# A change to a kernel

A Trainium2 kernel in raw Bass. Each change is traced through the code before it is run; then its result is given, and at the end why.

## The inputs

From the reference program:

~~~python
kernel_name = 'mk_sandwich_d2_jaxref_r8_d471f6'
~~~

The reference program's inputs, by name, type and shape:

~~~text
L0_attn_x: float32 [2, 1024, 128]
L0_attn_Wq: float32 [128, 128]
L0_attn_Wk: float32 [128, 128]
L0_attn_Wv: float32 [128, 128]
L0_attn_Wproj: float32 [128, 128]
L0_attn_bproj: float32 [128]
L0_attn_Wpre: float32 [128, 128]
L0_attn_bpre: float32 [128]
L0_attn_pi: float32 [1]
L0_ffn_router_weight: float32 [8, 128]
L0_ffn_ff_pre_act_weight: float32 [8, 512, 128]
L0_ffn_gate_weight: float32 [8, 512, 128]
L0_ffn_ff_post_act_weight: float32 [8, 128, 512]
L1_attn_Wq: float32 [128, 128]
L1_attn_Wk: float32 [32, 128]
L1_attn_Wv: float32 [32, 128]
L1_attn_Wo: float32 [128, 128]
L1_attn_E: float32 [255, 8]
L1_ffn_fc1_A: float32 [32, 128, 64]
L1_ffn_fc1_B: float32 [32, 64, 512]
L1_ffn_fc2_A: float32 [32, 512, 64]
L1_ffn_fc2_B: float32 [32, 64, 128]
L1_ffn_fc1_logits: float32 [32]
L1_ffn_fc2_logits: float32 [32]
~~~

## The kernel

This version passes the check below. Parts that the changes do not touch are left out, as marked.

~~~python
from contextlib import ExitStack, contextmanager
import concourse.bass as bass
from concourse import mybir
from concourse.alu_op_type import AluOpType as ALU
P = 128
B, N, C = 2, 1024, 128
TOK = B * N
NT = TOK // P
QT_N = N // P
H, DH = 16, 8
SPLIT = 3
KR = SPLIT * SPLIT * DH
# ... lines 13 to 15 left out
CH = 512
# ... lines 17 to 24 left out
REL = 3 * P
# ... lines 26 to 36 left out
class Chain:
    def __init__(self, eng, sem):
        self.eng, self.sem, self.n = eng, sem, 0
    def __call__(self, ins):
        self.n += 1
        ins.then_inc(self.sem, 1)
        self.eng.wait_ge(self.sem, self.n)
class Phase:
    def __init__(self, nc, tag):
        self.nc, self.tag, self.ctx, self.sems = nc, tag, ExitStack(), []
    def sb(self, name, shape, dt=F32):
        return self.ctx.enter_context(self.nc.sbuf_tensor(f"{self.tag}_{name}", shape, dt))
    def pb(self, name, shape, dt=F32):
        return self.ctx.enter_context(self.nc.psum_tensor(f"{self.tag}_{name}", shape, dt))
    def sem(self, name):
        s = self.nc.alloc_semaphore(f"{self.tag}_{name}")
        self.sems.append(s)
        return s
@contextmanager
def phase(nc, tag):
    ph = Phase(nc, tag)
# ... lines 58 to 63 left out
def layer_norm(nc, tag, src, dst=None, add_to=None):
    with phase(nc, tag) as ph:
# ... lines 66 to 68 left out
        s_var, s_std, s_own = ph.sem("var"), ph.sem("std"), ph.sem("own")
# ... lines 70 to 92 left out
def query_rows(eng, QT, qd, j, hs):
    src = qd.rearrange("i (d h) n -> (i d) (h n)", d=DH)[:, hs.start * N:hs.stop * N]
    return eng.dma_start(QT[j * SPLIT * DH:(j + 1) * SPLIT * DH, hs, :].rearrange("p h n -> p (h n)"), src)
def key_rows(eng, KT, kd, j, i, vs, nv):
    src = kd[j, 0:nv * DH, :].rearrange("(d v) n -> d (v n)", d=DH)[:, vs.start * N:vs.stop * N]
    r = (j * SPLIT + i) * DH
    return eng.dma_start(KT[r:r + DH, vs, :].rearrange("p v n -> p (v n)"), src)
def project(nc, tag, b, xn, wq, wk, wv, QT, KT, V, idf, qd, kd, s_near, s_rest, scale, far=None, pre=None, logits=None,
# ... lines 101 to 105 left out
    HN = N // 2
    with phase(nc, tag) as ph:
        xT = ph.sb("xT", [P, N])
        qp, kp = parts or (ph.sb("qp", [P, SPLIT, N], BF16), ph.sb("kp", [P, SPLIT, N], BF16))
        qparts, kparts = [qp[:, i, :] for i in range(SPLIT)], [kp[:, i, :] for i in range(SPLIT)]
        rq, rk = ph.sb("rq", [P, 2, HN]), ph.sb("rk", [P, 2, HN])
        psT = ph.pb("psT", [P, 2, HN])
# ... lines 113 to 115 left out
        (s_t, s_xT, s_q, s_k, s_v, s_pm, s_pre, s_l, s_even, s_odd, s_one) = (
            ph.sem(n) for n in "t xT q k v pm pre l even odd one".split())
        s_qhi, s_qr, s_qmid, s_qlo, s_khi, s_kr, s_kmid, s_klo = (ph.sem(n) for n in "qhi qr qmid qlo khi kr kmid klo".split())
        s_qd, s_kd = (s_parts, s_parts) if s_parts else (ph.sem("qd"), ph.sem("kd"))
        half = lambda c: slice(c * HN, (c + 1) * HN)
        with nc.Block() as block:
            @block.tensor
            def _(pe):
                for n in range(QT_N):
                    last = nc.tensor.transpose(psT[:, n // 4, (n % 4) * P:(n % 4 + 1) * P], xn[:, b * QT_N + n, :], idf[:])
# ... lines 126 to 131 left out
                if pre:
                    for c in range(2):
                        nc.tensor.matmul(psT[:, c, :], pre[0][:], xT[:, half(c)], start=True, stop=True).then_inc(s_pm, 1)
# ... lines 135 to 138 left out
                if pre:
                    negpi, L = logits
                    pe.wait_ge(s_pre, 2)
                    for t in range(QT_N):
                        for c in range(2):
                            if t:
                                pe.wait_ge(s_odd if c else s_even, t)
                            nc.tensor.matmul(psT[:, c, :], pre[2][:, t * P:(t + 1) * P], pre[2][:, half(c)], start=True, stop=True).then_inc(s_l, 1)
            @block.scalar
            def _(act):
                a = nc.scalar.activation
                for c in range(2):
                    act.wait_ge(s_t, c + 1)
                    a(xT[:, half(c)], psT[:, c, :], ACT.Copy).then_inc(s_xT, 1)
                for c in range(2):
                    act.wait_ge(s_q, c + 1)
                    a(qparts[0][:, half(c)], psQ[:, c, :], ACT.Copy, scale=scale).then_inc(s_qhi, 1)
                    act.wait_ge(s_k, c + 1)
                    if far is None:
                        a(kparts[0][0:kr, half(c)], psK[0:kr, c, :], ACT.Copy).then_inc(s_khi, 1)
# ... lines 159 to 161 left out
                    a(qparts[1][:, half(c)], rq[:, c, :], ACT.Copy).then_inc(s_qmid, 1)
                    act.wait_ge(s_kr, c + 1)
                    a(kparts[1][0:kr, half(c)], rk[0:kr, c, :], ACT.Copy).then_inc(s_kmid, 1)
                if pre:
                    for c in range(2):
                        act.wait_ge(s_pm, c + 1)
                        a(pre[2][:, half(c)], psT[:, c, :], ACT.Silu, bias=pre[1][:, 0:1]).then_inc(s_pre, 1)
                    negpi, L = logits
                    for t in range(QT_N):
                        act.wait_ge(s_l, 2 * t + 1)
                        a(L[:, t, 0:HN], psT[:, 0, :], ACT.Copy, scale=negpi[:, 0:1]).then_inc(s_even, 1)
            @block.vector
            def _(dve):
# ... lines 175 to 192 left out
                if pre:
                    negpi, L = logits
                    for t in range(QT_N):
                        dve.wait_ge(s_l, 2 * t + 2)
                        v.tensor_scalar(L[:, t, HN:N], psT[:, 1, :], negpi[:, 0:1], None, ALU.mult).then_inc(s_odd, 1)
# ... lines 198 to 202 left out
            def _(sp):
                def q_rows(i, hs, done):
                    query_rows(sp, QT, qd, i, hs).then_inc(done, 16)
                def k_rows(j, vs, done):
                    for i in range(SPLIT):
                        key_rows(sp, KT, kd, j, i, vs, nv).then_inc(done, 16)
                if earlier:
                    for j in range(SPLIT):
                        query_rows(sp, earlier[0], earlier[2], j, near[1]).then_inc(s_rest, 16)
                        for i in range(SPLIT):
# ... lines 213 to 218 left out
                if s_near:
                    sp.wait_ge(s_qd, 16 * SPLIT)
                    for i in range(SPLIT):
                        q_rows(i, near[0], s_near)
                    sp.wait_ge(s_kd, 16 * SPLIT)
                    for i in range(SPLIT):
                        k_rows(i, knear[0], s_near)
                if far is None:
                    for i in range(SPLIT):
                        q_rows(i, near[1], s_rest)
                        k_rows(i, knear[1], s_rest)
def attend_quads(nc, tag, b, QT, KT, V, L, attn, con, s_near, s_rest):
    QUADS, J, GRP = H // 4, 4, 4
    NTILE = QT_N * J
    W = DH + 1
    idf, fold = con["idf"], con["fold4"]
    with phase(nc, tag) as ph:
# ... lines 236 to 240 left out
        Os = ph.sb("Os", [P, GRP * P])
        rz = ph.sb("rz", [P, GRP, J])
        psS = ph.pb("psS", [P, 2, N])
        psT = ph.pb("psT", [P, 2, N // 2])
        psO = ph.pb("psO", [P, GRP * P])
        psF = ph.pb("psF", [P, GRP, P])
        (s_s, s_z, s_sub, s_t, s_exp, s_pv, s_vh, s_os, s_f, s_rz, s_div, s_clear) = (
            ph.sem(n) for n in "s z sub t exp pv vh os f rz div clear".split())
        with nc.Block() as block:
            @block.tensor
            def _(pe):
                def scores(hq, i, v):
# ... lines 253 to 258 left out
                    last.then_inc(s_s, 1)
                def values(hq, qt, first):
                    g = hq * QT_N + qt
                    pe.wait_ge(s_exp, (g + 1) * J * 2)
                    if qt == 0:
                        pe.wait_ge(s_vh, hq + 1)
                    if qt == GRP or (qt == 0 and not first):
                        pe.wait_ge(s_os, hq * 2 + qt // GRP)
                    for kt in range(QT_N):
                        for j in range(J):
                            last = nc.tensor.matmul(psO[32 * j:32 * j + 32, (qt % GRP) * P:(qt % GRP + 1) * P], Vh[:, kt, j, :],
                                                    Pt[:, qt % 2, j, kt * P:(kt + 1) * P], start=kt == 0, stop=kt == QT_N - 1)
                    last.then_inc(s_pv, 1)
                def to_rows(hq, o, first=False):
                    pe.wait_ge(s_os, hq * 2 + (o + 1))
                    if not first:
                        pe.wait_ge(s_div, hq * 2 + o)
                    for t in range(GRP):
                        last = nc.tensor.matmul(psF[:, t, 0:J * W], Os[:, t * P:(t + 1) * P], fold[:], start=True, stop=True)
                    last.then_inc(s_f, 1)
                def quad(hq, first=False, final=False):
                    for i in range(NTILE):
                        u = hq * NTILE + i
                        qt, j = i // J, i % J
                        pe.wait_ge(s_sub, u + 1)
                        for half in range(2):
                            if not (first and i == 0):
                                pe.wait_ge(s_exp, u * 2 + (half - 1))
                            for k in range(4):
                                kt = half * 4 + k
                                last = nc.tensor.transpose(psT[:, half, k * P:(k + 1) * P], Z[:, j, kt * P:(kt + 1) * P], idf[:])
# ... lines 290 to 292 left out
                        elif not final:
                            if first and i + 3 == NTILE:
                                pe.wait_ge(s_rest, 16 * (SPLIT + SPLIT * SPLIT))
# ... lines 296 to 304 left out
                pe.wait_ge(s_near, 16 * (SPLIT + SPLIT * SPLIT))
# ... lines 306 to 314 left out
            def _(dve):
                def divide(hq, o):
                    dve.wait_ge(s_f, hq * 2 + (o + 1))
                    rows = psF[:, :, 0:J * W].rearrange("p t (j d) -> p t j d", d=W)
                    nc.vector.reciprocal(rz[:], rows[:, :, :, DH]).then_inc(s_rz, 1)
                    dve.wait_ge(s_rz, hq * 2 + (o + 1))
                    out = attn[:, b * QT_N + o * GRP:b * QT_N + (o + 1) * GRP, bass.ts(hq, J * DH)]
                    nc.vector.tensor_tensor(out.rearrange("p t (j d) -> p t j d", d=DH), rows[:, :, :, 0:DH],
                                            spread(rz[:].unsqueeze(3), [P, GRP, J, DH]), ALU.mult).then_inc(s_div, 1)
                def quad(hq, first=False):
                    for i in range(NTILE):
                        u = hq * NTILE + i
                        qt, j = i // J, i % J
                        dve.wait_ge(s_s, u + 1)
# ... lines 329 to 331 left out
                        if qt == 5 and j == 3:
                            divide(hq, 0)
                        if qt == 1 and j == 3 and not first:
                            divide(hq - 1, 1)
                quad(0, first=True)
                with dve.Fori(1, QUADS) as hq:
                    quad(hq)
                divide(QUADS - 1, 1)
            @block.gpsimd
            def _(pool):
                nc.gpsimd.memset(Vh[:], 0.0).then_inc(s_clear, 1)
                pool.wait_ge(s_clear, 1)
                def quad(hq, first=False):
                    for i in range(NTILE):
                        j = i % J
                        pool.wait_ge(s_z, hq * NTILE + (i + 1))
                        nc.gpsimd.tensor_tensor(touch[:, 2, j:j + 1], m[:, j:j + 1], m[:, j:j + 1], ALU.add)
                        nc.gpsimd.tensor_scalar(Z[:, j, :], Z[:, j, :], -1.0, m[:, j:j + 1], ALU.mult, ALU.add).then_inc(s_sub, 1)
                        if i == 4:
                            if not first:
                                pool.wait_ge(s_pv, hq * QT_N)
                                nc.gpsimd.tensor_tensor(touch[:, 1, 0:1], Vh[:, 0, 0, 31:32], Vh[:, 0, 0, 31:32], ALU.add)
                            nc.gpsimd.tensor_copy(Vh[:, :, :, 0:W], V[:, :, bass.ds(hq * J, J), :]).then_inc(s_vh, 1)
                quad(0, first=True)
                with pool.Fori(1, QUADS) as hq:
                    quad(hq)
            @block.scalar
            def _(act):
                def copy_out(hq, o, first=False):
                    act.wait_ge(s_pv, hq * QT_N + (o + 1) * GRP)
                    if not first:
                        act.wait_ge(s_f, hq * 2 + o)
                    nc.scalar.activation(Os[:], psO[:], ACT.Copy).then_inc(s_os, 1)
                def quad(hq, first=False):
                    for i in range(NTILE):
                        u = hq * NTILE + i
                        qt, j = i // J, i % J
                        if qt == 5 and j == 0:
                            copy_out(hq, 0, first)
                        if qt == 1 and j == 0 and not first:
                            copy_out(hq - 1, 1)
                        if j == 0 and not (first and qt < 2):
                            act.wait_ge(s_pv, hq * QT_N + (qt - 1))
                        for half in range(2):
                            act.wait_ge(s_t, u * 2 + (half + 1))
                            nc.scalar.activation(Pt[:, qt % 2, j, half * (N // 2):(half + 1) * (N // 2)], psT[:, half, :], ACT.Exp).then_inc(s_exp, 1)
                quad(0, first=True)
                with act.Fori(1, QUADS) as hq:
                    quad(hq)
                copy_out(QUADS - 1, 1)
def attend_direct(nc, tag, QT, KT, V, attn, con, EBT, scratch, qd, kd, s_near, s_rest, s_parts):
    PB, J, GRP = (H // 4) * QT_N, 4, 4
    GROUPS = B * PB
    NQ, NK = SPLIT * H // J, SPLIT * SPLIT
    TILES = GROUPS * J
    W, BW, KM = DH + 1, 3 * P, KR + SPLIT
    ZR, AR, PR, RR = 3, 8, 6, 3
    idf, idb, fold = con["idf"], con["idb"], con["fold4"]
    lo = lambda qt: max(qt - 1, 0) * P
    hi = lambda qt: min(qt + 2, QT_N) * P
    band = lambda qt: [kt for kt in range(QT_N) if lo(qt) <= kt * P < hi(qt)]
    off = lambda qt: [kt for kt in range(QT_N) if kt not in band(qt)]
    order = lambda qt: band(qt) + off(qt)
    unit_item = lambda G, i: G * 13 + i + i // 2 + (1 if i >= 4 else 0)
    rel_item = lambda G, j: G * 13 + (2, 5, 9, 12)[j]
    extra_item = lambda G: G * 13 + 6
    def pieces(qt):
        found, at = [], 0
        for var, k0, k1 in ((1, lo(qt), N), (0, 0, lo(qt))):
            while k0 < k1:
                width = min(k1 - k0, 512 - at % 512)
                found.append((var, k0, width, at))
                k0, at = k0 + width, at + width
        return found
    with phase(nc, tag) as ph:
        rows = ph.sb("rows", [P, 4, REL])
        A = ph.sb("A", [P, AR, BW])
        Zb = ph.sb("Zb", [P, ZR, J, BW])
        mm = ph.sb("mm", [P, AR, 2])
        m = ph.sb("m", [P, ZR, J])
        neg = ph.sb("neg", [P, ZR, J])
        left = ph.sb("left", [P, J])
        mp = ph.sb("mp", [P, ZR, SPLIT, J], BF16)
        mr = ph.sb("mr", [P, 2, P], BF16)
        Pt = ph.sb("Pt", [P, PR, J * P])
# ... lines 417 to 427 stand in the diff
        s_one, s_load = ph.sem("one"), ph.sem("load")
        with nc.Block() as block:
            @block.tensor
            def _(pe):
                held = {}
                def take(n, user):
                    kind, count = held.get(n % RR, ("", 0))
                    held[n % RR] = user
                    if kind == "unit":
                        pe.wait_ge(s_exp, count)
                    if kind == "rel":
                        pe.wait_ge(s_rows, count)
                    if kind == "extra":
                        G = count
# ... lines 442 to 448 stand in the diff
                    if u == 0:
                        pe.wait_ge(s_near, 16 * (SPLIT + SPLIT * SPLIT))
                    if G == QT_N and j == 0:
                        pe.wait_ge(s_rest, 16 * (SPLIT + SPLIT * SPLIT))
                    if G == PB and j == 0:
                        pe.wait_ge(s_load, 16 * (NQ + NK))
                    out = take(rel_item(G - 3, j), ("rel", u + 1))
                    nc.tensor.matmul(out[:, 0:REL], QT[0:KR, b, hq * J + j, qt * P:(qt + 1) * P], EBT[0:KR, 0:REL], start=True, stop=True).then_inc(s_rel, 1)
                def scores(G, j, part):
                    u, b, hq, qt = G * J + j, G // PB, G % PB // QT_N, G % QT_N
                    if part == 0 and u >= 2:
                        pe.wait_ge(s_h, u - 1)
                    var, k0, width, at = pieces(qt)[part]
                    ins = nc.tensor.matmul(psS[:, u % 2, at:at + width], QT[0:KR, b, hq * J + j, qt * P:(qt + 1) * P],
                                           KT[0:KR, b, hq * 2 + var, k0:k0 + width], start=True, stop=True)
                    if part == len(pieces(qt)) - 1:
                        ins.then_inc(s_s, 1)
                def unit(G, i, ahead):
                    b, hq, qt = G // PB, G % PB // QT_N, G % QT_N
                    kt = order(qt)[i]
                    out = take(unit_item(G, i), ("unit", G * 8 + i + 1))
                    if kt in band(qt):
                        if i == 0:
                            pe.wait_ge(s_sub, (G + 1) * J)
                        for j in range(J):
                            last = nc.tensor.transpose(out[:, j * P:(j + 1) * P], Zb[:, G % ZR, j, kt * P - lo(qt):(kt + 1) * P - lo(qt)], idf[:])
                            if j == J - 1:
                                last.then_inc(s_u, 1)
                            if j < len(ahead):
                                scores(G + 2, i // 2, ahead[j])
                        return
                    if kt == off(qt)[0]:
                        pe.wait_ge(s_md[G % 2], 48 * (G // 2 + 1))
                    var = 0 if kt * P < lo(qt) else 1
                    nc.tensor.matmul(out, KT[0:KM, b, hq * 2 + var, kt * P:(kt + 1) * P],
                                     QT[0:KM, b, hq * J:(hq + 1) * J, qt * P:(qt + 1) * P], start=True, stop=True).then_inc(s_u, 1)
                    for part in ahead:
                        scores(G + 2, i // 2, part)
                def values(G, i):
                    b, hq, qt = G // PB, G % PB // QT_N, G % QT_N
                    q = G * 8 + i
                    if q == 0:
                        pe.wait_ge(s_vh, B * GKV)
                    if i == 0 and G and G % GRP == 0:
                        pe.wait_ge(s_os, G // GRP)
                    pe.wait_ge(s_exp, q + 1)
                    for j in range(J):
                        last = nc.tensor.matmul(psO[32 * j:32 * j + 32, (qt % GRP) * P:(qt % GRP + 1) * P], Vh[:, b, order(qt)[i], hq, :],
                                                Pt[:, q % PR, j * P:(j + 1) * P], start=i == 0, stop=i == QT_N - 1)
                    last.then_inc(s_pv, 1)
                def turn_max(G, out):
                    pe.wait_ge(s_mp, G + 1)
                    nc.tensor.transpose(out[0:SPLIT * J, 0:P // 2].bitcast(BF16), mp[:, G % ZR].rearrange("p s j -> p (s j)"), idb[:]).then_inc(s_mt, 1)
                def to_rows(c, out):
                    pe.wait_ge(s_os, c + 1)
                    for t in range(GRP):
                        last = nc.tensor.matmul(out[:, 256 + t * 64:256 + t * 64 + J * W], Os[:, t * P:(t + 1) * P], fold[:], start=True, stop=True)
                    last.then_inc(s_f, 1)
                for G in range(-3, GROUPS):
                    for i in range(QT_N):
                        ahead = []
                        if 0 <= G + 2 < GROUPS:
                            n = len(pieces((G + 2) % QT_N))
                            ahead = list(range((n + 1) // 2)) if i % 2 == 0 else list(range((n + 1) // 2, n))
                        if G >= 0:
                            unit(G, i, ahead)
                        else:
                            for part in ahead:
                                scores(G + 2, i // 2, part)
                        if i % 2:
                            if G + 3 < GROUPS:
                                relative(G + 3, i // 2)
                            if i == 1 and G >= 1:
                                values(G - 1, 6)
                                values(G - 1, 7)
                            if i > 1 and G >= 0:
                                values(G, i - 3)
                                values(G, i - 2)
                        if i == 3 and G >= -1:
                            out = take(extra_item(G), ("extra", G))
                            if G % 4 == 1 and G > 4:
                                to_rows(G // 4 - 1, out)
                            if G + 1 < GROUPS:
                                turn_max(G + 1, out)
                values(GROUPS - 1, 6)
                values(GROUPS - 1, 7)
                to_rows(GROUPS // GRP - 1, take(extra_item(GROUPS), ("extra", GROUPS)))
            @block.vector
            def _(dve):
                v = nc.vector
                def tile(G, j):
                    u, qt = G * J + j, G % QT_N
                    width = hi(qt) - lo(qt)
                    dve.wait_ge(s_bias[u % AR], 16 * (u // AR + 1))
                    if G >= ZR and j == 0:
                        dve.wait_ge(s_u, (G - ZR) * 8 + len(band((G - ZR) % QT_N)))
                    dve.wait_ge(s_s, u + 1)
                    v.reduce_max(mm[:, u % AR, 1:2], psS[:, u % 2, width:N], AX)
                    v.tensor_tensor_reduce(out=Zb[:, G % ZR, j, 0:width], in0=psS[:, u % 2, 0:width], in1=A[:, u % AR, 0:width], scale=1.0,
                                           scalar=-3e38, op0=ALU.add, op1=ALU.max, accum_out=mm[:, u % AR, 0:1]).then_inc(s_h, 1)
                def group_max(G):
                    dve.wait_ge(s_h, (G + 1) * J)
                    if G >= ZR:
# ... lines 552 to 570 stand in the diff
                    out = attn[:, b * QT_N + o * GRP:b * QT_N + (o + 1) * GRP, hq * J * DH:(hq + 1) * J * DH]
                    v.tensor_tensor(out.rearrange("p t (j d) -> p t j d", d=DH), got[:, :, :, 0:DH],
                                    spread(rz[:].unsqueeze(3), [P, GRP, J, DH]), ALU.mult).then_inc(s_div, 1)
                for G in range(-2, GROUPS):
                    for j in range(J):
                        if G + 2 < GROUPS:
                            tile(G + 2, j)
                            if j == J - 1:
# ... lines 579 to 591 stand in the diff
                own = Chain(pool, s_small)
                g.memset(Vh[:], 0.0).then_inc(s_clear, 1)
                pool.wait_ge(s_clear, 1)
                for b in range(B):
                    for k in range(GKV):
                        g.tensor_copy(Vh[:, b, :, k, 0:W], V[:, b, :, k, :]).then_inc(s_vh, 1)
                for G in range(GROUPS):
                    qt, z = G % QT_N, G % ZR
                    pool.wait_ge(s_m, G + 1)
                    if G >= ZR:
                        pool.wait_ge(s_mt, G - ZR + 1)
                    own(g.tensor_scalar(neg[:, z, :], m[:, z, :], -1.0, None, ALU.mult))
                    own(g.tensor_copy(mp[:, z, 0, :], neg[:, z, :]))
                    own(g.tensor_tensor(left[:], neg[:, z, :], mp[:, z, 0, :], ALU.subtract))
                    own(g.tensor_copy(mp[:, z, 1, :], left[:]))
                    own(g.tensor_tensor(left[:], left[:], mp[:, z, 1, :], ALU.subtract))
                    g.tensor_copy(mp[:, z, 2, :], left[:]).then_inc(s_mp, 1)
                    pool.wait_ge(s_mp, G + 1)
                    for j in range(J):
                        zb = Zb[:, z, j, 0:hi(qt) - lo(qt)]
                        g.tensor_scalar(zb, zb, 1.0, neg[:, z, j:j + 1], ALU.mult, ALU.add).then_inc(s_sub, 1)
            @block.scalar
            def _(act):
                def gather(G, j):
                    u = G * J + j
                    act.wait_ge(s_rel, u + 1)
# ... lines 618 to 623 stand in the diff
                            q = G * 8 + i
                            act.wait_ge(s_u, q + 1)
                            if q >= PR:
                                act.wait_ge(s_pv, q - PR + 1)
# ... lines 628 to 633 stand in the diff
                             spread(con["ones"][0:SPLIT, :].unsqueeze(1), [SPLIT, B * 2 * GKV * QT_N, P])).then_inc(s_one, 16)
                sp.wait_ge(s_one, 16)
                def store(u):
                    sp.wait_ge(s_rows, u + 1)
                    if u >= QT_N:
                        sp.wait_ge(s_bias[u % AR], 16 * (u // AR))
                    sp.dma_start(scratch[u % QT_N][:, 0:REL], rows[:, u % 4, :]).then_inc(s_wr[u % 4], 16)
                def fetch(u):
                    qt = (u // J) % QT_N
                    sp.wait_ge(s_wr[u % 4], 16 * (u // 4 + 1))
                    if u >= AR:
                        sp.wait_ge(s_h, u - AR + 1)
                    src = scratch[u % QT_N]
                    skew = bass.AP(src.tensor, src.offset + 255 - P * (qt - lo(qt) // P), [[BAND - 1, P], [1, hi(qt) - lo(qt)]])
                    sp.dma_start(A[:, u % AR, 0:hi(qt) - lo(qt)], skew).then_inc(s_bias[u % AR], 16)
                def max_rows(G):
                    b, hq, qt = G // PB, G % PB // QT_N, G % QT_N
                    sp.wait_ge(s_me, G + 1)
                    for s in range(SPLIT):
                        sp.dma_start(QT[KR + s:KR + s + 1, b, hq * J:(hq + 1) * J, qt * P:(qt + 1) * P], mr[s * J:(s + 1) * J, G % 2, :]).then_inc(s_md[G % 2], 16)
                for G in range(-3, GROUPS):
                    for j in range(J):
                        u = (G + 3) * J + j
                        if j == 2 and 0 <= G + 1 < GROUPS:
                            max_rows(G + 1)
                        if j == 3 and 4 <= G < 4 + NQ:
                            n = G - 4
                            if n == 0:
                                sp.wait_ge(s_parts, 16 * 2 * SPLIT)
                            query_rows(sp, QT[:, 1], qd[1], n // 4, slice(n % 4 * J, (n % 4 + 1) * J)).then_inc(s_load, 16)
                        if j == 3 and 4 + NQ <= G < 4 + NQ + NK:
                            n = G - 4 - NQ
                            key_rows(sp, KT[:, 1], kd[1], n // SPLIT, n % SPLIT, slice(0, 2 * GKV), 2 * GKV).then_inc(s_load, 16)
                        if u < TILES:
                            store(u)
                        if 1 <= u < TILES + 1:
                            fetch(u - 1)
                for i in range(AR):
                    sp.wait_ge(s_bias[i], 16 * (TILES // AR))
                for i in range(2):
                    sp.wait_ge(s_md[i], 48 * (GROUPS // 2))
def output_projection(nc, tag, attn, w, y, idf, residual=None, bias=None):
    with phase(nc, tag) as ph:
        aT = ph.sb("aT", [P, 2, CH])
        psT = ph.pb("psT", [P, 2, CH])
        psY = ph.pb("psY", [P, 2, TC, C])
        s_t, s_aT, s_y, s_out, s_own = (ph.sem(n) for n in "t aT y out own".split())
        with nc.Block() as block:
            @block.tensor
            def _(pe):
                for g in range(NCH + 1):
                    if g < NCH:
                        for t in range(TC):
                            last = nc.tensor.transpose(psT[:, g % 2, t * P:(t + 1) * P], attn[:, g * TC + t, :], idf[:])
                        last.then_inc(s_t, 1)
                    if g:
                        pe.wait_ge(s_aT, g)
                        if g >= 3:
                            pe.wait_ge(s_out, g - 2)
                        for t in range(TC):
                            last = nc.tensor.matmul(psY[:, (g - 1) % 2, t, :], aT[:, (g - 1) % 2, t * P:(t + 1) * P], w[:],
                                                    start=True, stop=True)
                        last.then_inc(s_y, 1)
            @block.scalar
            def _(act):
                for g in range(NCH):
                    act.wait_ge(s_t, g + 1)
                    if g >= 2:
                        act.wait_ge(s_y, g - 1)
                    nc.scalar.activation(aT[:, g % 2, :], psT[:, g % 2, :], ACT.Copy).then_inc(s_aT, 1)
            @block.vector
            def _(dve):
                own = Chain(dve, s_own)
                if bias is not None:
                    own(nc.vector.tensor_tensor(residual[:], residual[:], spread(bias[:].unsqueeze(1), [P, NT, C]), ALU.add))
                for g in range(NCH):
                    dve.wait_ge(s_y, g + 1)
                    out = y[:, g * TC:(g + 1) * TC, :]
                    if residual is None:
                        nc.vector.tensor_copy(out, psY[:, g % 2]).then_inc(s_out, 1)
                    else:
                        nc.vector.tensor_tensor(out, psY[:, g % 2], residual[:, g * TC:(g + 1) * TC, :], ALU.add).then_inc(s_out, 1)
def to_columns(nc, tag, xn, hT, idf, router=None, logits=None):
    with phase(nc, tag) as ph:
        psT = ph.pb("psT", [P, 2, CH])
        psL = ph.pb("psL", [P, NT, E])
        s_t, s_h, s_l, s_done = (ph.sem(n) for n in "t h l done".split())
        with nc.Block() as block:
            @block.tensor
            def _(pe):
                for g in range(NCH):
                    if g >= 2:
                        pe.wait_ge(s_h, g - 1)
                    for t in range(TC):
                        last = nc.tensor.transpose(psT[:, g % 2, t * P:(t + 1) * P], xn[:, g * TC + t, :], idf[:])
                    last.then_inc(s_t, 1)
                if router is not None:
                    pe.wait_ge(s_h, NCH)
# ... lines 732 to 735 left out
            def _(act):
                for g in range(NCH):
                    act.wait_ge(s_t, g + 1)
                    nc.scalar.activation(hT[:, g * CH:(g + 1) * CH], psT[:, g % 2, :], ACT.Copy).then_inc(s_h, 1)
# ... lines 740 to 744 left out
def sparse_experts(nc, tag, logits, xr, y, con, wp, wg, wo, W1, W2, primitives, logit_rows, logit_all, xin, ydr, s_init):
    full = [P, NT, E]
    flat = "p t e -> p (t e)"
    with phase(nc, tag) as ph:
        p, w, sel, key = (ph.sb(n, full) for n in "p w sel key".split())
# ... lines 750 to 753 left out
        ok, thr, cnt, hot, lo, unit, step, tmp = (ph.sb(n, [P, 1]) for n in "ok thr cnt hot lo unit step tmp".split())
# ... lines 755 to 763 left out
        (A1, s_a1), (B1, s_b1), (A2, s_a2), (B2, s_b2) = (
            (ph.sb(n, [P, KT_C, cols]), ph.sem(n)) for n, cols in (("A1", C), ("B1", DFF), ("A2", DFF), ("B2", C)))
# ... lines 766 to 780 left out
        (s_own, s_exp, s_arg, s_wide, s_col, s_ok, s_n, s_thr, s_cmp, s_pre, s_kept, s_place) = (
            ph.sem(n) for n in "own exp arg wide col ok n thr cmp pre kept place".split())
        s_l, s_larg, s_lexp, s_sc, s_mm, s_w12 = (ph.sem(n) for n in "l larg lexp sc mm w12".split())
        s_idx, s_out, s_y = (ph.sem(n) for n in "idx out yl".split())
        s_w = [ph.sem("w0"), ph.sem("w1")]
        s_xe = [ph.sem(f"xe{i}") for i in range(3)]
        s_t, s_h, s_pg, s_sg, s_ye, s_o, s_oe, s_add = (ph.sem(n) for n in "t h pg sg ye o oe add".split())
        rev, jfac, onehot0, blk, sub, ones, sel16 = (con[n] for n in "rev jfac j blk below ones sel16".split())
# ... lines 789 to 794 left out
        with nc.Block() as block:
            @block.sync
            def _(sp):
# ... lines 798 to 802 left out
                def rows(e):
# ... lines 804 to 806 left out
                for dst, sem, src in ((A1, s_a1, primitives[0]), (B2, s_b2, primitives[3]), (B1, s_b1, primitives[1]), (A2, s_a2, primitives[2])):
                    sp.dma_start(dst[:], src.rearrange("(k p) n -> p k n", p=P)).then_inc(sem, 16)
# ... lines 809 to 811 left out
                for e in range(3):
                    rows(e)
                for e in range(2, E):
                    sp.wait_ge(s_o, e - 1)
                    weights(e)
                    if e + 1 < E:
                        sp.wait_ge(s_add, SLOTS * 16 * (e - 1))
                        rows(e + 1)
# ... lines 820 to 823 left out
            def _(dve):
# ... lines 825 to 829 left out
                dve.wait_ge(s_exp, 1)
# ... lines 831 to 952 left out
            def _(act):
                act.wait_ge(s_arg, 1)
                nc.scalar.activation(p[:], p[:], ACT.Exp).then_inc(s_exp, 1)
# ... lines 956 to 958 left out
                def turn(e):
# ... lines 960 to 962 left out
                    nc.scalar.activation(he[:, e % 2, :], psA[:, 0:CAP], ACT.Copy).then_inc(s_h, 1)
# ... lines 964 to 974 left out
            def _(pe):
# ... lines 976 to 993 left out
                nc.tensor.matmul(psR[:, 0, :], sub[:], eqb[:].rearrange(flat), start=True, stop=True)
                nc.tensor.matmul(psR[:, 1, :], ones[:], eqb[:].rearrange(flat), start=True, stop=True).then_inc(s_pre, 1)
                pe.wait_ge(s_kept, 1)
                nc.tensor.matmul(psK[:, 0, :], sub[:], keptb[:].rearrange(flat), start=True, stop=True)
# ... lines 998 to 1009 left out
                def turn(e):
                    pe.wait_ge(s_xe[e % 3], 16 * (e // 3 + 1))
                    if e:
                        pe.wait_ge(s_h, e)
# ... lines 1014 to 1028 left out
                for e in range(E):
                    pe.wait_ge(s_h, e + 1)
# ... lines 1031 to 1061 left out
def feed_forward(nc, tag, hT, W1, W2, y):
    with phase(nc, tag) as ph:
# ... lines 1064 to 1066 left out
        s_h, s_g, s_y, s_out = (ph.sem(n) for n in "h g y out".split())
        with nc.Block() as block:
            @block.tensor
            def _(pe):
                for c in range(NCH + 1):
                    if c < NCH:
                        for f in range(FT):
# ... lines 1074 to 1076 left out
                            nc.tensor.matmul(psH[:, f % 2, :], W1[:, f * P:(f + 1) * P], hT[:, c * CH:(c + 1) * CH],
                                             start=True, stop=True).then_inc(s_h, 1)
# ... lines 1079 to 1088 left out
            def _(act):
                for c in range(NCH):
                    if c >= 2:
                        act.wait_ge(s_y, c - 1)
                    for f in range(FT):
                        act.wait_ge(s_h, c * FT + f + 1)
# ... lines 1095 to 1100 left out
def sandwich(nc: bass.Bass, x, wqkv0, wpre, bpre, wproj, bproj, pi, router, moe_pre, moe_gate, moe_post,
             wqkv1, wo1, far, band, a1, b1, a2, b2, logit_rows, logit_all, con_f, out):
    keep = ExitStack()
    sb = lambda name, shape, dt=F32: keep.enter_context(nc.sbuf_tensor(name, shape, dt))
    scratch = nc.dram_tensor("relative_rows", (QT_N, P, BAND), F32, kind="Internal").ap()
    qd = nc.dram_tensor("query_parts", (B, SPLIT, P, N), BF16, kind="Internal").ap()
    kd = nc.dram_tensor("key_parts", (B, SPLIT, P, N), BF16, kind="Internal").ap()
# ... lines 1108 to 1125 left out
    with phase(nc, "load") as ph:
        s_x, s_c, s_id, s_fold = ph.sem("x"), ph.sem("c"), ph.sem("id"), ph.sem("fold")
# ... lines 1128 to 1175 left out
    with phase(nc, "a0") as ph:
# ... lines 1177 to 1179 left out
        s_in, s_pi = ph.sem("in"), ph.sem("pi")
# ... lines 1181 to 1195 left out
        for b in range(B):
            with phase(nc, f"a0b{b}") as pb_:
# ... lines 1198 to 1201 left out
                s_near, s_rest = pb_.sem("near"), pb_.sem("rest")
# ... lines 1203 to 1206 left out
    with phase(nc, "e") as ph:
# ... lines 1208 to 1210 left out
        s_ids = ph.sem("ids")
# ... lines 1212 to 1221 left out
    with phase(nc, "a1") as ph:
# ... lines 1223 to 1226 left out
        ebp = ph.sb("ebp", [P, SPLIT, BAND // P, DH], BF16)
        ebx = ph.sb("ebx", [P, BAND // P, SPLIT, SPLIT, DH], BF16)
        EBT = ph.sb("EBT", [P, BAND], BF16)
        with phase(nc, "band") as pw:
            psB = pw.pb("psB", [P, BAND // P, P], BF16)
            s_in, s_own, s_x, s_t = (pw.sem(n) for n in "in own x t".split())
            with nc.Block() as block:
# ... lines 1234 to 1243 left out
                def _(dve):
# ... lines 1245 to 1249 left out
                    for i in range(SPLIT):
                        own(nc.vector.tensor_copy(ebp[:, i], eb[:]))
                        if i < SPLIT - 1:
                            own(nc.vector.tensor_tensor(eb[:], eb[:], ebp[:, i], ALU.subtract))
                    for j in range(SPLIT):
                        last = nc.vector.tensor_copy(ebx[:, :, j], spread(ebp[:, j].unsqueeze(2), [P, BAND // P, SPLIT, DH]))
# ... lines 1256 to 1265 left out
        with phase(nc, "a1b") as pb_:
            QT, KT = pb_.sb("QT", [P, B, H, N], BF16), pb_.sb("KT", [P, B, 2 * GKV, N], BF16)
            V = pb_.sb("V", [P, B, QT_N, GKV, DH + 1])
            qp, kp = pb_.sb("qp", [P, SPLIT, N], BF16), pb_.sb("kp", [P, SPLIT, N], BF16)
            s_near, s_rest, s_parts = pb_.sem("near"), pb_.sem("rest"), pb_.sem("parts")
# ... lines 1271 to 1283 left out
    with phase(nc, "store") as ph:
        s_out = ph.sem("out")
# ... lines 1286 to 1291 left out
def kernel(**inputs):
# ... lines 1293 to 1297 left out
    rel = a["L1_attn_E"]
    last = rel.shape[0] - 1
    band = rel[np.clip(255 - np.arange(BAND), -(last // 2), last // 2) + last // 2]
    groups = a["L1_attn_Wk"].shape[0] // heads
    far = np.concatenate([np.tile(rel[last], groups), np.tile(rel[0], groups)])
# ... lines 1303 to 1342 left out
~~~

## The check

Each version is built for the chip and then run in the instruction-level simulator with its race detector on. The run must end, and the outputs must be finite and agree with the reference within bounds. A version can fail by a data race, a semaphore race, a deadlock, NaN or inf, wrong values, a read of memory that it has not written, or a refusal by the build. The simulator fills memory that was never written with NaN and refuses most reads of bytes that still belong to an earlier tile. The race detector takes semaphore waits and drains, with what follows from them, as order. Queue order serves between TensorE's matmuls and transposes, except in the row-tile case below; on another engine it does not order a compute instruction's write after an earlier compute instruction's read, whatever the distance. It also counts as data races, when nothing orders them, two engines on one PSUM bank and 32-partition quadrant, reads included; two matmuls from different row tiles of one tiling mode into one bank and quadrant; and two Pool instructions in which different Q7 cores both read or both write the same 16 partitions, the cores being counted from each operand's start partition. A wait on an engine's compute instruction covers its earlier compute instructions. Most reads of SBUF or PSUM bytes last written under another tensor's name are refused, padding included.

## Change 1, to the kernel above

~~~diff
--- before.py
+++ after.py
@@ -417,11 +417,12 @@
         Vh = ph.sb("Vh", [P, B, QT_N, GKV, 32])
         Os = ph.sb("Os", [P, GRP * P])
         rz = ph.sb("rz", [P, GRP, J])
+        sums = ph.sb("sums", [P, GRP, J * W])
         psS = ph.pb("psS", [P, 2, N])
         psT = ph.pb("psT", [P, RR, J * P])
         psO = ph.pb("psO", [P, GRP * P])
-        (s_rel, s_rows, s_s, s_h, s_m, s_sub, s_mp, s_mt, s_me, s_u, s_exp, s_pv, s_os, s_f, s_rz, s_div, s_clear, s_vh, s_small) = (
-            ph.sem(n) for n in "rel rows s h m sub mp mt me u exp pv os f rz div clear vh small".split())
+        (s_rel, s_rows, s_s, s_h, s_m, s_sub, s_mp, s_mt, s_me, s_u, s_exp, s_pv, s_os, s_f, s_rz, s_div, s_clear, s_vh, s_small, s_sums) = (
+            ph.sem(n) for n in "rel rows s h m sub mp mt me u exp pv os f rz div clear vh small sums".split())
         s_wr = [ph.sem(f"wr{i}") for i in range(4)]
         s_bias = [ph.sem(f"bias{i}") for i in range(AR)]
         s_md = [ph.sem("md0"), ph.sem("md1")]
@@ -442,7 +443,7 @@
                         if G + 1 < GROUPS:
                             pe.wait_ge(s_me, G + 2)
                         if G % 4 == 1 and G > 4:
-                            pe.wait_ge(s_div, G // 4)
+                            pe.wait_ge(s_sums, G // 4)
                     return psT[:, n % RR, :]
                 def relative(G, j):
                     u, b, hq, qt = G * J + j, G // PB, G % PB // QT_N, G % QT_N
@@ -552,19 +553,14 @@
                         dve.wait_ge(s_mp, G - ZR + 1)
                     u = G * J % AR
                     v.reduce_max(m[:, G % ZR, :], mm[:, u:u + J, :], AX).then_inc(s_m, 1)
-                def max_rows(G):
-                    dve.wait_ge(s_mt, G + 1)
-                    if G >= 2:
-                        dve.wait_ge(s_md[G % 2], 48 * (G // 2))
-                    v.tensor_copy(mr[0:SPLIT * J, G % 2, :], psT[0:SPLIT * J, extra_item(G - 1) % RR, 0:P // 2].bitcast(BF16)).then_inc(s_me, 1)
                 def copy_out(c):
                     dve.wait_ge(s_pv, (c + 1) * GRP * 8)
                     if c:
                         dve.wait_ge(s_f, c)
                     v.tensor_copy(Os[:], psO[:]).then_inc(s_os, 1)
-                def divide(c, n):
-                    dve.wait_ge(s_f, c + 1)
-                    got = psT[:, n % RR, 256:512].rearrange("p (t k) -> p t k", t=GRP)[:, :, 0:J * W].rearrange("p t (j d) -> p t j d", d=W)
+                def divide(c):
+                    dve.wait_ge(s_sums, c + 1)
+                    got = sums[:].rearrange("p t (j d) -> p t j d", d=W)
                     v.reciprocal(rz[:], got[:, :, :, DH]).then_inc(s_rz, 1)
                     dve.wait_ge(s_rz, c + 1)
                     b, hq, o = c // 8, c % 8 // 2, c % 2
@@ -579,13 +575,10 @@
                                 group_max(G + 2)
                         if j == 0 and G > 0 and G % GRP == 0:
                             copy_out(G // GRP - 1)
-                        if j == 1:
-                            if G >= -1 and G + 1 < GROUPS:
-                                max_rows(G + 1)
-                            if G % 4 == 1 and G > 4:
-                                divide(G // 4 - 1, extra_item(G))
+                        if j == 1 and G % 4 == 1 and G > 4:
+                            divide(G // 4 - 1)
                 copy_out(GROUPS // GRP - 1)
-                divide(GROUPS // GRP - 1, extra_item(GROUPS))
+                divide(GROUPS // GRP - 1)
             @block.gpsimd
             def _(pool):
                 g = nc.gpsimd
@@ -618,6 +611,17 @@
                     if u >= 4:
                         act.wait_ge(s_wr[u % 4], 16 * (u // 4))
                     nc.scalar.activation(rows[:, u % 4, :], psT[:, rel_item(G - 3, j) % RR, 0:REL], ACT.Copy).then_inc(s_rows, 1)
+                def max_rows(G):
+                    act.wait_ge(s_mt, G + 1)
+                    if G >= 2:
+                        act.wait_ge(s_md[G % 2], 48 * (G // 2))
+                    nc.scalar.activation(mr[0:SPLIT * J, G % 2, :], psT[0:SPLIT * J, extra_item(G - 1) % RR, 0:P // 2].bitcast(BF16), ACT.Copy).then_inc(s_me, 1)
+                def take_sums(c, n):
+                    act.wait_ge(s_f, c + 1)
+                    if c:
+                        act.wait_ge(s_div, c)
+                    got = psT[:, n % RR, 256:512].rearrange("p (t k) -> p t k", t=GRP)[:, :, 0:J * W]
+                    nc.scalar.activation(sums[:], got, ACT.Copy).then_inc(s_sums, 1)
                 for G in range(-3, GROUPS):
                     for i in range(QT_N):
                         if G >= 0:
@@ -628,6 +632,11 @@
                             nc.scalar.activation(Pt[:, q % PR, :], psT[:, unit_item(G, i) % RR, :], ACT.Exp).then_inc(s_exp, 1)
                         if i % 2 and G + 3 < GROUPS:
                             gather(G + 3, i // 2)
+                        if i == 3 and G >= -1 and G + 1 < GROUPS:
+                            max_rows(G + 1)
+                        if i == 3 and G % 4 == 1 and G > 4:
+                            take_sums(G // 4 - 1, extra_item(G))
+                take_sums(GROUPS // GRP - 1, extra_item(GROUPS))
             @block.sync
             def _(sp):
                 sp.dma_start(KT[KR:KM].rearrange("p b a n -> p (b a n)").rearrange("p (r n) -> p r n", n=P),
~~~

### Trace

1. Hunks in order.
- Hunk 1 adds the SBUF tensor `sums` [P, 4, 36] fp32 (576 bytes a partition) and the semaphore `s_sums`.
- Hunk 2: in PE's `take`, the reuse wait on an "extra" slot goes from `s_div` to `s_sums`, count `G // 4`.
- Hunk 3 removes `max_rows` from VectorE (waits on `s_mt`, `s_md`; increment `s_me`). `divide` now reads `sums` after `s_sums` rather than `psT` after `s_f`.
- Hunk 4 drops the VectorE call of `max_rows` and the slot argument of `divide`.
- Hunk 5 adds `max_rows` and `take_sums` on ScalarE. They read `psT` and write `mr` and `sums`.
- Hunk 6 places both at `i == 3` of ScalarE's loop, with one last `take_sums` after it.

2. Hunk 1, shapes and space. W = 9, so J * W = 36. `sums` is 576 bytes, and most other residents of that phase's parents are left out, so no total is formed. PSUM is unchanged: `psS` 4 banks, `psT` 3, `psO` 1. One name serves a tensor and a semaphore, as `rows` and `m` already do; the two are made by different calls. One more semaphore is small beside the 256 of the core.

3. Operands of the new instructions. `max_rows` reads `psT[0:12, slot, 0:64].bitcast(BF16)`, which is [12, 128], into `mr[0:12, G % 2, :]`, also [12, 128] bf16. The Trainium skill's PSUM page lets ScalarE read any dtype at element alignment. The output is SBUF, so the 4-byte PSUM write rule does not apply. A Copy through fp32 keeps bf16 values.
`take_sums` reads columns 256:512 as [P, 4, 64], cut to [P, 4, 36], and writes `sums[:]` of the same shape. VectorE's `got[:, :, :, DH]` is [P, 4, 4], as is `rz`. Both SBUF inputs of the multiply start at partition 0.

4. Slot arithmetic. PE uses `psT[:, n % RR, :]` with n = `extra_item(G)` = 13G + 6. For G = -1, n = -7, slot 2; ScalarE's `max_rows(0)` uses `extra_item(-1)`, slot 2. For G = 5, n = 71, slot 2; both ScalarE calls name it. For the tail, n = 838, slot 1, on both sides. The indices agree.

5. Could ScalarE read the extra bank while PE still writes it? At G = 5, PE runs `to_rows(0)` (increment `s_f`) and then `turn_max(6)` (increment `s_mt`) into the same bank. ScalarE calls `max_rows(6)` first, which waits for `s_mt` 7, PE's last write there. `take_sums(0)` follows. Were `take_sums` first, its read could meet the transpose; the printed order avoids that. At G = 63 neither group of data is written: 63 % 4 = 3, and G + 1 = 64. At the tail only `to_rows(15)` writes, and `s_f` 16 covers it.

6. Does the bank's next PE user wait for both reads? After extra G = 5 (item 71) the slot's next item is 74, `rel_item(5, 2)`. `take` waits for `s_me` 7 and for `s_sums` 1. ScalarE's count after `max_rows(6)` is 7 and after `take_sums(0)` is 1. At G = 61 the count is 15 and c = 14, which gives 15. VectorE no longer touches `psT`.

7. `sums` and `rz` across turns. `take_sums(1)` writes `sums` after `s_div` 1, which is on the multiply of `divide(0)` and so covers the reciprocal as well. `divide(1)` writes `rz`, which `divide(0)`'s multiply read on the same queue; queue order alone would not serve. Formerly the path was `s_div`, PE, `s_f`. Now it is `s_div` 1 to ScalarE, then `s_sums` 2 to VectorE. That replaces the order.

8. `mr` reuse. `max_rows(2)` writes `mr[:, 0]` after `s_md[0]` reaches 48, the three DMAs of group 0. SP issues group 2's DMAs only after `s_me` 3, so no later increment can fill that count. SP reads `mr` after `s_me`, which is now on ScalarE's write.

9. Waits removed from VectorE. Did `s_mt` order anything else there? `tile(G + 2, j)` overwrites `mm` slots that `group_max(G)` read on the same engine, since AR is 8. The tile waits for `s_s`; PE's `scores(G + 2, 0)` comes in `unit(G, 0)` after `pe.wait_ge(s_sub, (G + 1) * J)`, and Pool reached that after `s_m` G + 1, which is on that `group_max`. The order stands. `m` reuse keeps `s_mp`; `Zb` keeps `s_u`; `A` is refilled after `s_h`; `Os` keeps `s_f`.

10. Deadlock, first trip. ScalarE at (G = -1, i = 3) waits for `s_mt` 1. PE's `turn_max(0)` needs `s_mp` 1, which needs `group_max(0)` in VectorE's turn -2. That needs biases 0 to 3. `fetch(3)` follows `store(4)`, which needs `s_rows` 5, from `gather(1, 0)` at ScalarE's (-2, 1). All of it precedes the wait. SP's `max_rows(0)`, at its turn -1 with j = 2, needs `gather(2, 0)` and `gather(2, 1)` before it; ScalarE issued both by (-1, 3).

11. Middle trip, G = 5. Before PE's `to_rows` and `turn_max(6)` it needs units 0 to 3, `relative(8, 1)` and `values(5, 0)`, `values(5, 1)`. ScalarE has done exps 0 to 3 and gathers 0 and 1 by then. `scores(7, 1)` (u = 29) needs `s_h` 28, VectorE's turn 4. `to_rows(0)` needs `s_os` 1, from `copy_out(0)` in turn 4. `turn_max(6)` needs `group_max(6)`, also turn 4; its last bias, u = 27, is fetched in SP's turn 4 at j = 0 after `gather(7, 0)`, at ScalarE's (4, 1).
VectorE then waits in `divide(0)` at (5, j = 1) on `s_sums` 1, and nothing ScalarE awaits there comes later on VectorE. `max_rows(6)` wants `s_md[0]` 144, from group 4's DMAs, SP's turn 3. No cycle.

12. Last trip. VectorE's `copy_out(15)` waits for `s_pv` 512 and `s_f` 15; PE then runs `to_rows(15)` after `s_os` 16. ScalarE's last `take_sums(15)` waits for `s_f` 16 and `s_div` 15 (`divide(14)` at G = 61). `divide(15)` waits for `s_sums` 16. The counts come to 16 calls on each side: c = 0 to 14 at G = 5 to 61, and the tail.

13. Unwritten bytes and values. Four matmuls of 36 columns fill every byte that `take_sums` reads, and `take_sums` fills all of `sums` before `divide`. Exp and Copy can share a table set, since copy is a filler of every set. The arithmetic of `divide` is unchanged.

14. Weighing: no fault was met. The riskiest access is ScalarE's read of the extra bank that holds both the transpose and the row sums. It closes on `act.wait_ge(s_mt, G + 1)` ahead of `take_sums`, with `s_me` and `pe.wait_ge(s_sums, G // 4)` guarding reuse. The phase's total space is the part that cannot be summed. The forecast is a pass.

Verdict before the run: it passes the check (chance of passing: 91 in 100).

### Result

The version passed the check. It also gave the right result on a Trainium2 chip.

## Why change 1 passed

A near version failed with a data race:

~~~text
PsumBankConflict: PSUM bank conflict (core 0): Activation READ(t1_psT) and the earlier PE WRITE(t1_psT) both use PSUM bank 6, partitions 0-31, and nothing orders them: the earlier instruction is PE instruction #5682 and engine Activation is only synchronized with PE instructions through #5681.
Prior Instruction I-11471 :  PE Matmult wait:S[t1_mp]>=7 out=[dt.bfloat16@t1_psT_set+2048:[[3072, 12], [1, 128]]] in=[dt.bfloat16@idb_set:[[128, 128], [1, 128]], dt.bfloat16@t1_mp_set:[[36, 128], [1, 12]]] start_tensor_calc=True stop_tensor_calc=True is_transpose=True tile_size=(128, 32) tile_position=(0, 0)  update:S[t1_mt]++1
[cut]
~~~

From that version to this one:

~~~diff
--- before.py
+++ after.py
@@ -633,8 +633,8 @@
                         if i % 2 and G + 3 < GROUPS:
                             gather(G + 3, i // 2)
+                        if i == 3 and G >= -1 and G + 1 < GROUPS:
+                            max_rows(G + 1)
                         if i == 3 and G % 4 == 1 and G > 4:
                             take_sums(G // 4 - 1, extra_item(G))
-                        if i == 3 and G >= -1 and G + 1 < GROUPS:
-                            max_rows(G + 1)
                 take_sums(GROUPS // GRP - 1, extra_item(GROUPS))
             @block.sync
~~~

The most fragile place is the extra `psT` bank at G = 5. PE issues `to_rows(0)`, whose last matmul increments `s_f`, and then `turn_max(6)`, a transpose into the same bank that increments `s_mt`. ScalarE reads that bank twice. `take_sums(0)` waits only for `s_f` 1, which does not cover the later transpose.

What keeps it right is that `max_rows(G + 1)` is issued first. Its `act.wait_ge(s_mt, G + 1)` waits for 7, so both reads come after both PE writes. `s_me` and `s_sums` then hold PE's next user of the bank.

The near version put `take_sums` ahead of `max_rows`. Its message names PE #5682, a transpose with `wait:S[t1_mp]>=7` and `S[t1_mt]++1`, which is `turn_max(6)`. Activation was synchronized only through #5681, likely the last matmul of `to_rows(0)`. The reading instruction is not printed; likely it is `take_sums(0)`. Bank 6 fits slot 2 after four `psS` banks.

The deciding rule, from the check and the PSUM page, is that two engines on one bank and quadrant must be ordered, even at disjoint columns. The kernel before the change also called `max_rows` before `divide`, on VectorE.

The trace in hindsight. Step 5 decided it: it put the hazard at G = 5 and said "Were `take_sums` first, its read could meet the transpose", which is what the near version's message shows. The recount agrees: items 71 and 838 fall in slots 2 and 1, the next user of slot 2 is item 74 with waits of 7 and 1, group 6 waits for `s_md[0]` 144, and `take_sums` runs 16 times. Step 2 left the phase's space and semaphore total open because lines are left out; the build that passed settles both. Step 13 took Copy to share a set with Exp from the ScalarE page; no left-out line is needed there.

To carry over. When the readers of a shared PSUM bank move to another engine, check that the first read there waits for the last TensorE write into that bank, not just for the write that made its own columns.
